# A change to a kernel

A Trainium2 kernel in raw Bass for eight cores. Each change is traced through the code before it is run; then its result is given, and at the end why.

## The inputs

From the reference program:

~~~python
kernel_name = 'mk_decoder_preln_d1_seqx_r4_3db0e2'
~~~

The reference program's inputs, by name, type and shape, before any split over the cores:

~~~text
x: float32 [8, 512, 512]
ctx_2048: float32 [8, 64, 512]
itok_BxS_0_1023: int32 [8, 512]
L0_attn_wq: float32 [512, 512]
L0_attn_wk: float32 [512, 256]
L0_attn_wv: float32 [512, 256]
L0_attn_wo: float32 [512, 512]
L0_xattn_W_kvc: float32 [512, 128]
L0_xattn_W_dq: float32 [512, 192]
L0_xattn_W_uq: float32 [192, 2048]
L0_xattn_W_qr: float32 [192, 1024]
L0_xattn_W_uk: float32 [128, 2048]
L0_xattn_W_kr: float32 [128, 64]
L0_xattn_W_uv: float32 [128, 2048]
L0_xattn_W_o: float32 [2048, 512]
L0_ffn_w_gate: float32 [2048, 512]
L0_ffn_w_up: float32 [2048, 512]
L0_ffn_w_down: float32 [512, 2048]
~~~

## The kernel

This version passes the check below. Parts that the changes do not touch are left out, as marked.

~~~python
from contextlib import ExitStack
import concourse.bass as bass
from concourse import mybir
P = 128
F32 = mybir.dt.float32
F32R = mybir.dt.float32r
BF16 = mybir.dt.bfloat16
F8 = mybir.dt.float8e4
I32 = mybir.dt.int32
ALU = mybir.AluOpType
ACT = mybir.ActivationFunctionType
AX = mybir.AxisListType
NCORES = 8
S, D = 512, 512
NT, KC = S // P, D // P
# ... lines 16 to 19 left out
F = 2048
FC, FG = F // P, F // 512
EPS = 1e-5
NEG = -1e30
MAGIC = 12582912.0
SELF_SCALE = float(HD) ** -0.5
X_SCALE = float(P + R) ** -0.5
C512 = float(D) ** -0.5
C2048 = float(F) ** -0.5
STACKED = 6 * 16
MAX_JOBS = [(8 * (n // 16) + 2 * (n % 4), n % 16 // 4, 2 + 2 * (n % 3)) for n in range(32)]
BESIDE = [("none",), ("values", 2, 0), ("values", 2, 1), ("values", 3, 0), ("values", 3, 1), ("none",), ("outputs", 0),
          ("none",), ("outputs", 1), ("none",), ("outputs", 2), ("none",), ("outputs", 3), ("none",), ("none",), ("none",),
          ("none",), ("outputs", 4), ("none",), ("outputs", 5), ("none",), ("outputs", 6), ("none",), ("outputs", 7),
          ("none",), ("none",), ("none",), ("none",), ("none",), ("none",), ("none",), ("none",)]
SIGNS_BESIDE = [13, 16, 24, 27]
SUMS_BESIDE = [15, 18, 26, 29]
MAXIMA_AT = 2
WEIGHED = [6, 0, 6, 0]
TOTAL_BANK = [0, 0, 5]
FRONT_BANK = [7, 6, 0, 7]
GATE_BANK = [1, 3, 1, 3]
UP_BANK = [[2, 4, 5, 6], [2, 4, 5, 6], [2, 0, 6, 2], [2, 0, 6, 7]]
HIDDEN_BANK = [[4, 5, 6, 7], [4, 5, 6, 7], [4, 5, 6, 7], [2, 3, 4, 5]]
DOWN_T_BANK = [[2, 3], [2, 3], [0, 6], [0, 6]]
DOWN_BANK = [1, 0, 1, 7]
SEMAPHORES = """
x_in0 x_in1 x_in2 x_in3 in_ident in_ctx in_wk in_wq in_wv in_rope in_wuk in_wuqT in_wuv in_wox0 in_wox1 in_wox2 in_wox3
# ... lines 48 to 54 stand in the diff
xt_lo low_half high_half hid_sum hid_diff had2_ps f2sc f2round f2int
f2int_tail f2intT_ps f2intT f2intT_tail down_ps y dve_step pool_step
""".split()
def block_kernel(nc, x, seg, ctxT, wq, wk, wv, wo, wkvc, wdq, wuqT, wqr, wuk, wkr2, wkrs2, wuv, wox,
                 gateT, upT, downT, had, rope_self, rope_cross, krope, iota, ident, out):
    ctx = ExitStack()
    with ctx:
        base, end = 16512, 229344
        at_byte = [base]
        def room(size):
            start = at_byte[0]
            at_byte[0] += (size + 31) // 32 * 32
            assert at_byte[0] <= end, at_byte[0] - end
            return start
        def place(name, shape, dt, offset=None):
            size = {F32: 4, F32R: 4, I32: 4, BF16: 2, F8: 1}[dt]
            for n in shape[1:]:
                size *= n
            return nc.alloc_sbuf_tensor_at(name, shape, dt, offset=room(size) if offset is None else offset)
        A_W = room(16384)
        wq_sb = place("wq_sb", [P, KC, D], F32, A_W)
        wk_sb = place("wk_sb", [P, KC, G * HD], F32, A_W + 8192)
        wv_sb = place("wv_sb", [P, KC, G * HD], F32, A_W + 12288)
        wo_sb = place("wo_sb", [P, KC, D], F32, A_W)
        wqr0 = place("wqr0", [QH, H * R], F32, A_W + 8192)
        wqr1 = place("wqr1", [QH, H * R], F32, A_W + 12288)
        A_ROT = room(16384)
        rot = place("rot", [P, 4, S], F32, A_ROT)
# ... lines 83 to 85 left out
        A_ROPE = room(4096)
        rope_sb = place("rope_sb", [P, 2, S], F32, A_ROPE)
        wdq_sb = place("wdq_sb", [P, KC, QC], F32, A_ROPE)
        ident_f = place("ident_f", [P, P], F32)
        ident_b = place("ident_b", [P, P], BF16)
        ones = place("ones", [P, P], F32)
        iota_sb = place("iota_sb", [P, LK], F32)
        maskt = place("maskt", [P, NT, LK], F32)
        mask_lo = place("mask_lo", [P, LK], F32)
        xcur = place("xcur", [P, NT, D], F32)
        seg_i = place("seg_i", [P, NT], I32)
        seg_f = place("seg_f", [P, NT], F32)
        seg_8 = place("seg_8", [P, NT], F32)
        stats = place("stats", [P, 12, 6], F32)
        mv = place("mv", [P, 12, 2], F32)
        vare = place("vare", [P, 12], F32)
        rstd = place("rstd", [P, 12], F32)
        mhalf = place("mhalf", [P, 1], F32)
        negmax = place("negmax", [P, NT, H], F32)
        negsplit = place("negsplit", [P, 2, NT, H], F32R)
        xmax = place("xmax", [P, NT, H], F32)
        xsum = place("xsum", [P, NT, H], F32)
        xrec = place("xrec", [P, NT, H], F32)
        fs = place("fs", [P, NT, 8], F32)
        f2s = place("f2s", [P, NT, 8], F32)
        gmax = place("gmax", [P, NT, FG], F32)
        wabs = place("wabs", [P, 3, 4], F32)
# ... lines 113 to 118 stand in the diff
        A_AK = room(8192)
        ak0 = place("ak0", [QH, H * LK], F32, A_AK)
        ak1 = place("ak1", [QH, H * LK], F32, A_AK + 4096)
        kd = place("kd", [P, 2, P], F32)
        A_ST = room(32768)
        wst = place("wst", [P, KC * F], F32, A_ST)
        gate_w = place("gate_w", [P, KC, F], F8)
        A_UP = room(8192)
        up_w = place("up_w", [P, KC, F], F8, A_UP)
        qs = place("qs", [P, H, S], F32R, A_Q)
        ks = place("ks", [P, G, S], F32R, A_K)
        vw = place("vw", [P, NT, G * HD], F32, A_V)
        pt = [place(f"pt{n}", [P, 1024], F32, A_P + 4096 * n if n < 4 else A_W + 8192 + 4096 * (n - 4)) for n in range(6)]
        parts1 = place("parts1", [P, 4, S], F32R, A_VP + 7168)
        psum = place("psum", [P, 2, 1024], F32, A_ROT + 8192)
        xT = place("xT", [P, KC, S], F32, A_XT)
        xq_hi = place("xq_hi", [P, KC, S], F32R, A_UP)
        xq_lo = place("xq_lo", [P, KC, S], F32R, A_AK)
        wq_hi = place("wq_hi", [P, KC, D], F32R, A_ST + 16384)
        wq_lo = place("wq_lo", [P, KC, D], F32R, A_ST + 24576)
        aT = place("aT", [P, KC, S], F32, A_XT)
        xn = place("xn", [P, 2, D], F32, A_XN)
        rows = place("rows", [H, S], F32R, A_XN)
        rcp = place("rcp", [P, S], F32, A_XN + 2048)
        vp = place("vp", [P, HP, D], F32, A_VP)
        ctxT_sb = place("ctxT_sb", [P, KC, LK], F32, A_VP)
        wkvc_sb = place("wkvc_sb", [P, KC, KVC], F32, A_VP + 1024)
# ... lines 146 to 179 left out
        fv2 = place("fv2", [P, F], F32, A_Q)
        f2q = place("f2q", [P, 2, F], BF16, A_VP)
        f2qT = place("f2qT", [P, FC, P], BF16, A_Q + 28672)
        ps = ctx.enter_context(nc.psum_tensor("ps", [P, 8, 512], F32))
        sems = {n: ctx.enter_context(nc.semaphore(n)) for n in SEMAPHORES}
        ternary_w = (gate_w, up_w, down_w)
# ... lines 186 to 197 left out
        def _(sp):
# ... lines 199 to 201 left out
            def load_ffn(n, quarters=range(4)):
                w = (gateT, upT, downT)[n].rearrange("(c p) n -> p c n", p=P)
                to = wst[:, :].rearrange("p (c n) -> p c n", n=w.shape[2])
                for quarter in quarters:
                    if n:
                        sp.wait_ge(sems["ternary"], 4 * n + quarter - 3)
                    c = slice(w.shape[1] // 4 * quarter, w.shape[1] // 4 * (quarter + 1))
                    load(f"in_ffn{quarter}", (to[:, c, :], w[:, c, :]))
# ... lines 210 to 273 left out
        def _(pe):
# ... lines 275 to 294 left out
            def project_keys(odd, half):
                pe.wait_ge(sems["xt"], 2 * half + 2)
                pe.wait_ge(sems["in_wk"], 16)
                q = slice(256 * half, 256 * half + 256)
# ... lines 299 to 304 left out
            def project(j):
                pe.wait_ge(sems["xq_lo"], 2)
                pe.wait_ge(sems["wq_lo" if j == 1 else "wq_lo2"], 1)
                for odd in range(2):
                    b = 2 + 2 * j + odd
                    take(b)
                    cols = slice((2 * j - 2 + odd) * P, (2 * j - 1 + odd) * P)
                    for c in range(KC):
                        mm = three_products(ps[:, b, :], wq_hi[:, c, cols], wq_lo[:, c, cols], xq_hi[:, c, :], xq_lo[:, c, :],
# ... lines 314 to 360 left out
            def sum_weights(n):
                pe.wait_ge(sems["wabs"], 4 * n + 4)
                b = TOTAL_BANK[n]
                take(b)
                pe.matmul(ps[:, b, 0:4], ones[:, :], wabs[:, n, :], start=True, stop=True).then_inc(sems["wtot_ps"], 1)
                reader[b] = ("wtot", n + 1)
# ... lines 367 to 412 left out
            def denominators(c, part=0, parts=1):
# ... lines 414 to 418 left out
                for strip in range(4):
                    cols = slice(512 * (strip % 2), 512 * (strip % 2) + 512)
                    p = pt[(8 * c + 2 * part + 2 + strip // 2) % 6][:, cols] if part else psum[:, strip // 2, cols]
# ... lines 422 to 452 left out
            def rope_queries(half):
# ... lines 454 to 456 left out
                for p in range(HP):
# ... lines 458 to 460 left out
                    q = slice(256 * half, 256 * half + 256)
                    cols = slice(p * P, (p + 1) * P)
                    for k in range(2):
                        mm = three_products(ps[:, b, 0:256], wqr_hi[k][:, cols], wqr_lo[k][:, cols], qc[k][:, q],
# ... lines 465 to 467 left out
            def cross_scores(t):
                pe.wait_ge(sems["ak_lo"], 2)
                q = slice(t * P, t * P + P)
                ql = slice((t % 2) * P, (t % 2) * P + P)
                for hb in range(2):
                    b = 4 + 2 * (t % 2) + hb
                    take(b)
                    cols = slice(512 * hb, 512 * hb + 512)
                    for k in range(2):
                        three_products(ps[:, b, :], qc[k][:, q], qc_lo[k][:, q], ak_hi[k][:, cols], ak_lo[k][:, cols], k == 0)
# ... lines 478 to 563 left out
            def ffn_down(t):
                if t == 0:
                    pe.wait_ge(sems["ternary"], 12)
# ... lines 567 to 601 left out
            for n in range(32):
# ... lines 603 to 608 left out
                elif work == "outputs":
                    values_to_outputs(which[0], which[0] % 2)
                elif n >= 28:
# ... lines 612 to 614 left out
            sum_weights(0)
# ... lines 616 to 618 left out
            scores(0)
            scores(1)
            for j in range(0, 2 * H, 2):
                if j + 2 == H:
                    pe.wait_ge(sems["rows_in"], 64)
                if j + 2 < 2 * H:
                    scores(j + 2)
                    scores(j + 3)
                if j == MAXIMA_AT:
                    maxima_to_rows(1)
                weigh(j // 8, j % 8 // 2)
                if j and j % 8 == 0:
                    denominators(j // 8 - 1)
                if j >= 2 * H - 4:
                    if j == 2 * H - 4:
                        denominators(KC - 1, 0, 3)
                    denominators(KC - 1, (j - 2 * H + 6) // 2, 3)
            pe.wait_ge(sems["in_wo"], 16)
            pe.wait_ge(sems["at"], KC - 1)
            for t in range(2):
                project_out(t, range(KC - 1))
            pe.wait_ge(sems["at"], KC)
            for t in range(2):
                project_out(t, (KC - 1,))
            for t in range(2, NT):
                project_out(t, range(KC))
            transposes_of_xn(4, 4)
# ... lines 646 to 657 stand in the diff
            rope_queries(1)
# ... lines 659 to 669 stand in the diff
            pe.wait_ge(sems["in_had"], 16)
            ffn_rotate(0)
            transposes_of_xn(9, FRONT_BANK[1])
            cross_out(3, range(4))
            pe.wait_ge(sems["ident_b"], 1)
            ffn_integers(0)
            ffn_rotate(1)
            cross_out(3, range(4, HP))
            pe.wait_ge(sems["ternary"], 8)
            for t in range(NT + 3):
                if t < NT:
                    ffn_gate_up(t, (0, 1))
                if t + 1 < NT:
                    ffn_integers(t + 1)
                if t + 2 < NT:
                    transposes_of_xn(8 + t + 2, FRONT_BANK[t + 2])
                if t < NT:
                    ffn_gate_up(t, (2, 3))
                if 2 <= t < NT + 2:
                    ffn_hidden_rotate(t - 2)
                if t + 2 < NT:
                    ffn_rotate(t + 2)
                if t >= 3:
                    ffn_down_transposes(t - 3, (1,) if t < NT + 2 else (0, 1))
                    ffn_down(t - 3)
        @block.scalar
        def _(act):
            def copy_out(name, k, to, b, cols=512):
                act.wait_ge(sems[name + "_ps"], k)
                act.copy(to, ps[0:to.shape[0], b, 0:cols]).then_inc(sems[name], 1)
            def evacuate_xt(n, b, to):
                act.wait_ge(sems["xt_ps"], n + 1)
                act.copy(to, ps[:, b, :].rearrange("p (c q) -> p c q", c=KC)).then_inc(sems["xt"], 1)
            def high_parts(j):
                act.wait_ge(sems["rope_c"], 2 * j + 2)
                if j == 2:
                    act.wait_ge(sems["stack0"], STACKED)
                for odd in range(2):
                    act.copy((parts1 if j == 1 else parts)[:, odd, :], rot[:, 2 * odd, :]).then_inc(sems["rope_h"], 1)
            def signs(n, quarter):
                act.wait_ge(sems[f"in_ffn{quarter}"], 16 * (n + 1))
                cols = slice(F * quarter, F * (quarter + 1))
                w = ternary_w[n][:, :, :].rearrange("p c n -> p (c n)")[:, cols]
                act.activation(w, wst[:, cols], ACT.Sign, saturate=False).then_inc(sems["signs"], 1)
            def sums(n, quarter):
                act.wait_ge(sems["signs"], 4 * n + quarter + 1)
# ... lines 716 to 724 stand in the diff
            def maxima(hg):
                act.wait_ge(sems["nmt_ps"], hg + 1)
                if hg:
                    act.wait_ge(sems["rows_in"], 32)
                act.copy(rows[:, :], ps[0:H, 0, :]).then_inc(sems["nmt"], 1)
            def exponentials(j):
                act.wait_ge(sems["st_ps"], j + 1)
                if j >= 6:
                    act.wait_ge(sems["pv"], (j - 6) // 2 + 1)
                    act.wait_ge(sems["high_sum" if j % 2 else "low_sum"], (j - 6) // 4 + 1)
                b0 = 2 + 2 * (j % 2)
                act.activation(pt[j % 6][:, :], ps[:, b0:b0 + 2, :].rearrange("p b q -> p (b q)"), ACT.Exp,
                               scale=SELF_SCALE).then_inc(sems["probs"], 1)
            def cross_exp(t):
                act.wait_ge(sems["centred"], t + 1)
                e = ex[:, t % 2, :, :].rearrange("p h k -> p (h k)")
                act.activation(e, e, ACT.Exp, scale=X_SCALE).then_inc(sems["xexp"], 1)
            def cross_evacuate(t):
                for hb in range(2):
                    act.wait_ge(sems["pt_ps"], 2 * t + hb + 1)
                    if t > 1:
                        act.wait_ge(sems["xo_ps"], t - 1)
                    act.copy(ptx[t % 2][:, 4 * hb:4 * hb + 4, :].rearrange("p c q -> p (c q)"), ps[:, hb, :]
                             ).then_inc(sems["ptx"], 1)
            def ffn_xt(t):
                if t:
                    act.wait_ge(sems["had_ps"], t)
                evacuate_xt(8 + t, FRONT_BANK[t], xT3[:, :, :])
            def ffn_round(t):
                act.wait_ge(sems["fsc"], t + 1)
                act.activation(fv[:, :], ps[:, FRONT_BANK[t], :], ACT.Copy, bias=MAGIC, scale=fs[:, t, 2:3]
# ... lines 756 to 759 left out
                act.activation(fq[:, :], fv[:, :], ACT.Copy, bias=-MAGIC).then_inc(sems["fint"], 1)
# ... lines 761 to 775 left out
            def ffn_round2(t):
                act.wait_ge(sems["f2sc"], t + 1)
                for half in range(2):
# ... lines 779 to 781 left out
                    cols = slice(1024 * half, 1024 * half + 1024)
                    act.activation(fv2[:, cols], ps[:, b0:b0 + 2, :].rearrange("p b q -> p (b q)"), ACT.Copy, bias=MAGIC,
                                   scale=f2s[:, t, 2:3]).then_inc(sems["f2round"], 1)
            def ffn_integers2(t):
                for half in range(2) if t < 2 else (1,):
                    cols = slice(1024 * half, 1024 * half + 1024)
# ... lines 788 to 790 left out
                    act.activation(f2q[:, t % 2, cols], fv2[:, cols], ACT.Copy, bias=-MAGIC).then_inc(sems["f2int"], 1)
# ... lines 792 to 800 left out
            for t in range(NT):
                q = slice(t * P, (t + 1) * P)
# ... lines 803 to 806 left out
            for half in range(2):
                cols = slice(256 * half, 256 * half + 256)
                act.copy(wq_hi[:, :, cols], wq_sb[:, :, cols]).then_inc(sems["wq_hi"], 1)
# ... lines 810 to 812 left out
            for half in range(2):
                copy_out("kT", half + 1, kT[:, 8 * half:8 * half + 8, :].rearrange("p h k -> p (h k)"), half)
            for half in range(2):
                for m in range(2):
                    copy_out("ak", 2 * half + m + 1, (ak0, ak1)[m][:, 512 * half:512 * half + 512], m)
                if half:
                    high_parts(2)
                copy_out("vT", half + 1, vT[:, 8 * half:8 * half + 8, :].rearrange("p h k -> p (h k)"), half)
            values(0)
            values(1)
            for n in range(32):
                work, *which = BESIDE[n]
                if work == "values" and which[1] == 1:
                    values(which[0])
                elif work == "outputs":
                    p = which[0]
                    if p == 0:
                        act.wait_ge(sems["kd"], 4)
                        act.wait_ge(sems["stack1"], STACKED)
                    copy_out("vo", p + 1, vp[:, p, :], p % 2)
                if n == 21:
                    maxima(0)
                elif n in SIGNS_BESIDE:
                    signs(0, SIGNS_BESIDE.index(n))
                elif n in SUMS_BESIDE:
                    sums(0, SUMS_BESIDE.index(n))
            for j in range(2 * H):
# ... lines 840 to 851 stand in the diff
                if half:
# ... lines 853 to 877 stand in the diff
            ffn_intT(0)
            ffn_round(1)
            for t in range(NT + 3):
                if t < NT:
                    ffn_silu(t, (0, 1))
                if t >= 3:
                    ffn_integers2(t - 3)
                if t + 1 < NT:
                    ffn_intT(t + 1)
                if t + 2 < NT:
                    ffn_xt(t + 2)
                if t < NT:
                    ffn_silu(t, (2, 3))
                if t + 2 < NT:
                    ffn_round(t + 2)
                if t >= 3:
                    ffn_int2T(t - 3)
                if 2 <= t < NT + 2:
                    ffn_round2(t - 2)
        @block.vector
        def _(dve):
            steps = [0]
            def step(ins):
                steps[0] += 1
                ins.then_inc(sems["dve_step"], 1)
            def settle():
                dve.wait_ge(sems["dve_step"], steps[0])
            def ln_stats(n, src):
                step(dve.bn_stats(stats[:, n, :], src))
                settle()
                dve.bn_aggr(mv[:, n, :], stats[:, n, :]).then_inc(sems["mv"], 1)
            def ln_normalise(n, src):
                dve.wait_ge(sems["rstd"], n + 1)
                if n > 1:
                    dve.wait_ge(sems["xt_ps"], n - 1)
                dve.tensor_scalar(xn[:, n % 2, :], src, mv[:, n, 0:1], rstd[:, n:n + 1], ALU.subtract, ALU.mult
                                  ).then_inc(sems["xn"], 1)
            def context_keys():
                dve.wait_ge(sems["kr_ps"], 1)
                for n in range(2):
                    for v in range(2):
                        last = dve.tensor_tensor(ktmp[:, 2 * v + n, :], ps[:, 1, n * LK:(n + 1) * LK],
                                                 krope_sb[:, 2 * v + n, :], ALU.mult)
                last.then_inc(sems["kr"], 1)
                dve.wait_ge(sems["kr"], 1)
                dve.wait_ge(sems["kd_zero"], 1)
                for v in range(2):
                    for u in range(2):
                        q = slice(64 * u, 64 * u + 64)
                        dve.tensor_tensor(kd[q, v, q], ktmp[q, 2 * v, :], ktmp[q, 2 * v + 1, :], ALU.add
                                          ).then_inc(sems["kd"], 1)
            def thresholds(n):
                dve.wait_ge(sems["wtot_ps"], n + 1)
                dve.tensor_reduce(wsum[:, n:n + 1], ps[:, TOTAL_BANK[n], 0:4], AX.X, ALU.add).then_inc(sems["wtot"], 1)
# ... lines 932 to 944 stand in the diff
                for v in (0, 2, 1, 3):
                    dve.wait_ge(sems["proj"], 2 * j + v % 2 + 1)
                    dve.tensor_tensor(rot[:, v, :], ps[:, 2 + 2 * j + v % 2, :], rope_sb[:, (v + v // 2) % 2, :],
                                      ALU.mult).then_inc(sems["rope_m"], 1)
            def combine(j):
                dve.wait_ge(sems["rope_m"], 4 * j + 4)
                dve.tensor_tensor(rot[:, 0, :], rot[:, 0, :], rot[:, 1, :], ALU.subtract).then_inc(sems["rope_c"], 1)
                dve.tensor_tensor(rot[:, 2, :], rot[:, 2, :], rot[:, 3, :], ALU.add).then_inc(sems["rope_c"], 1)
            def low_parts(j):
                to = parts1 if j == 1 else parts
                for odd in range(2):
                    dve.wait_ge(sems["rope_h"], 2 * j + odd + 1)
                    dve.tensor_tensor(to[:, 2 + odd, :], rot[:, 2 * odd, :], to[:, odd, :].bitcast(F32),
                                      ALU.subtract).then_inc(sems["rope_l"], 1)
            def maximum(n):
                h, t, b0 = MAX_JOBS[n]
                dve.wait_ge(sems["smax_ps"], n + 1)
                dve.tensor_reduce(negmax[:, t, h:h + 2], ps[:, b0:b0 + 2, :], AX.X, ALU.max, negate=True
                                  ).then_inc(sems["smax"], 1)
            def split_maxima(hg):
                dve.wait_ge(sems["smax"], 16 * (hg + 1))
                m = negmax[:, :, 8 * hg:8 * hg + 8]
                step(dve.tensor_copy(negsplit[:, hg, :, 0:8], m))
                settle()
                dve.tensor_tensor(negsplit[:, hg, :, 8:16], m, negsplit[:, hg, :, 0:8].bitcast(F32), ALU.subtract
                                  ).then_inc(sems["nms"], 1)
            def sum_probabilities(n):
                first, second = (pt[(4 * n + m) % 6][:, :] for m in (1, 3))
                total = psum[:, 1, :]
                if n % 2:
                    dve.wait_ge(sems["probs"], 4 * n + 2)
                    dve.wait_ge(sems["high_sum"], n)
                    step(dve.tensor_tensor(total, total, first, ALU.add))
                    dve.wait_ge(sems["probs"], 4 * n + 4)
                    settle()
                    dve.tensor_tensor(total, total, second, ALU.add).then_inc(sems["high_sum"], 1)
# ... lines 981 to 986 left out
                dve.tensor_tensor(total, first, second, ALU.add).then_inc(sems["high_sum"], 1)
            def normalise_heads(c):
# ... lines 989 to 993 left out
                step(dve.reciprocal(rcp[:, :], ps[:, b + 1, :]))
                settle()
                dve.tensor_tensor(aT[:, c, :], ps[:, b, :], rcp[:, :], ALU.mult).then_inc(sems["at"], 1)
            def rotate_queries(half):
# ... lines 998 to 1001 left out
                for p in range(HP):
                    m = HP * half + p
                    dve.wait_ge(sems["xr_ps"], m + 1)
                    q = slice(256 * half, 256 * half + 256)
                    dve.tensor_tensor(xc[:, p, :], ps[:, m % 4, 0:256], ropex_sb[:, 0, q], ALU.mult)
                    dve.tensor_tensor(xs[:, p, :], ps[:, m % 4, 0:256], ropex_sb[:, 1, q], ALU.mult
                                      ).then_inc(sems["xcs"], 1)
            def latent_low(half):
                for m in range(2):
                    dve.wait_ge(sems["qc"], 2 * half + m + 1)
                    q = slice(256 * half, 256 * half + 256)
# ... lines 1013 to 1022 left out
            def mask_and_centre(t):
# ... lines 1024 to 1030 left out
                dve.tensor_tensor(e, ps[:, b0:b0 + 2, :].rearrange("p b (h k) -> p (b h) k", k=LK),
                                  maskt[:, t:t + 1, :].broadcast_to([P, H, LK]), ALU.add).then_inc(sems["masked"], 1)
                dve.wait_ge(sems["masked"], t + 1)
                step(dve.tensor_reduce(xmax[:, t, :], e, AX.X, ALU.max))
# ... lines 1035 to 1037 left out
            def denominators(t):
                dve.wait_ge(sems["xexp"], t + 1)
                step(dve.tensor_reduce(xsum[:, t, :], ex[:, t % 2, :, :], AX.X, ALU.add))
                settle()
                dve.reciprocal(xrec[:, t, :], xsum[:, t, :]).then_inc(sems["xden"], 1)
            def residual2(t):
                dve.wait_ge(sems["xo_ps"], t + 1)
                dve.tensor_tensor(xcur[:, t, :], ps[:, 2 + t % 2, :], xcur[:, t, :], ALU.add).then_inc(sems["x2"], 1)
# ... lines 1046 to 1050 left out
            def ffn_scales(t):
                dve.wait_ge(sems["had_ps"], t + 1)
                step(dve.tensor_reduce(fs[:, t, 0:1], ps[:, FRONT_BANK[t], :], AX.X, ALU.max, apply_absolute_value=True))
                settle()
                step(dve.tensor_scalar(fs[:, t, 1:2], fs[:, t, 0:1], C512, EPS, ALU.mult, ALU.max))
                settle()
                step(dve.reciprocal(fs[:, t, 4:5], fs[:, t, 1:2]))
                for w in range(2):
                    step(dve.tensor_scalar(fs[:, t, 5 + w:6 + w], fs[:, t, 1:2], wsc[:, w:w + 1], 1.0 / 127.0,
                                           ALU.mult, ALU.mult))
                settle()
                dve.tensor_scalar(fs[:, t, 2:3], fs[:, t, 4:5], 127.0 * C512, None, ALU.mult).then_inc(sems["fsc"], 1)
                if t:
                    dve.wait_ge(sems["fintT_ps"], t)
                dve.tensor_scalar(gdiag[:, :], ident_f[:, :], fs[:, t, 5:6], None, ALU.mult).then_inc(sems["gdiag"], 1)
            def ffn_xt_low(t):
                dve.wait_ge(sems["xt"], 8 + t + 1)
                dve.tensor_tensor(xT3_lo[:, :, :].rearrange("p c q -> p (c q)"), ps[:, FRONT_BANK[t], :],
                                  xT3[:, :, :].bitcast(F32).rearrange("p c q -> p (c q)"), ALU.subtract
                                  ).then_inc(sems["xt_lo"], 1)
            def scaled_gate(t, g):
                n = FG * t + g
                dve.wait_ge(sems["gate_ps"], n + 1)
                if n > 1:
                    dve.wait_ge(sems["silu"], n - 1)
                dve.tensor_tensor(sg[:, n % 2, :].rearrange("p (u q) -> p u q", u=4),
                                  ps[:, GATE_BANK[g], :].rearrange("p (u q) -> p u q", u=4),
                                  gsc[:, t % 2:t % 2 + 1, :].broadcast_to([P, 4, P]), ALU.mult).then_inc(sems["sg"], 1)
            def hidden(t, g):
                n = FG * t + g
                dve.wait_ge(sems["silu"], n + 1)
# ... lines 1082 to 1087 stand in the diff
                if level == 0:
                    dve.wait_ge(sems["hid"], FG * t + FG)
                else:
                    settle()
                src, dst = (hid[t % 3], hid_b[t % 2]) if level % 2 == 0 else (hid_b[t % 2], hid[t % 3])
                a, b = (w[:, FC // 2:FC, :].rearrange("p (r u m) q -> p r u (m q)", u=2, m=1 << level) for w in (src, dst))
                step(dve.tensor_tensor(b[:, :, 0, :], a[:, :, 0, :], a[:, :, 1, :], ALU.add))
                last = dve.tensor_tensor(b[:, :, 1, :], a[:, :, 0, :], a[:, :, 1, :], ALU.subtract)
                if level == 2:
                    last.then_inc(sems["high_half"], 1)
                else:
                    step(last)
            def hidden_sums(t):
                dve.wait_ge(sems["low_half"], t + 1)
                dve.wait_ge(sems["high_half"], t + 1)
                a = hid_b[t % 2]
                dve.tensor_tensor(hid[t % 3][:, 0:FC // 2, :], a[:, 0:FC // 2, :], a[:, FC // 2:FC, :], ALU.add
                                  ).then_inc(sems["hid_sum"], 1)
            def ffn_maxima2(t):
                for g in range(FG):
                    dve.wait_ge(sems["had2_ps"], FG * t + g + 1)
                    step(dve.tensor_reduce(gmax[:, t, g:g + 1], ps[:, HIDDEN_BANK[t][g], :], AX.X, ALU.max,
                                           apply_absolute_value=True))
            def ffn_scales2(t):
                settle()
                step(dve.tensor_reduce(f2s[:, t, 0:1], gmax[:, t, :], AX.X, ALU.max))
                settle()
                step(dve.tensor_scalar(f2s[:, t, 3:4], f2s[:, t, 0:1], fs[:, t, 6:7], C2048, ALU.mult, ALU.mult))
                settle()
                step(dve.tensor_scalar(f2s[:, t, 1:2], f2s[:, t, 3:4], EPS, None, ALU.max))
                settle()
                step(dve.reciprocal(f2s[:, t, 4:5], f2s[:, t, 1:2]))
                step(dve.tensor_scalar(f2s[:, t, 5:6], f2s[:, t, 1:2], wsc[:, 2:3], 1.0 / 127.0, ALU.mult, ALU.mult))
                settle()
                dve.tensor_scalar(f2s[:, t, 2:3], f2s[:, t, 4:5], fs[:, t, 6:7], 127.0 * C2048, ALU.mult, ALU.mult
                                  ).then_inc(sems["f2sc"], 1)
            def ffn_integers2(t):
                dve.wait_ge(sems["f2round"], 2 * t + 1)
                dve.wait_ge(sems["f2intT_ps"], 2 * t - 2)
                dve.tensor_scalar(f2q[:, t % 2, 0:1024], fv2[:, 0:1024], MAGIC, None, ALU.subtract
# ... lines 1128 to 1133 left out
            def ffn_out(t):
                dve.wait_ge(sems["down_ps"], t + 1)
                dve.scalar_tensor_tensor(xcur[:, t, :], ps[:, DOWN_BANK[t], :], f2s[:, t, 5:6], xcur[:, t, :],
                                         ALU.mult, ALU.add).then_inc(sems["y"], 1)
# ... lines 1138 to 1143 left out
            for half in range(2):
                q = slice(256 * half, 256 * half + 256)
# ... lines 1146 to 1153 left out
            combine(0)
            low_parts(0)
            rotate(1)
            combine(1)
            low_parts(1)
            context_keys()
            rotate(2)
            for n in range(32):
                maximum(n)
                if n % 16 == 15:
                    split_maxima(n // 16)
            thresholds(0)
            ternary(0, 0)
            ternary(0, 1)
            for n in range(2 * KC - 1):
                sum_probabilities(n)
                if n in (0, 3):
                    ternary(0, 2 + n // 3)
                if n and n % 2 == 0:
                    normalise_heads(n // 2 - 1)
            normalise_heads(KC - 1)
            for t in range(NT):
                dve.wait_ge(sems["wo_ps"], t + 1)
                dve.tensor_tensor(xcur[:, t, :], ps[:, t + 2, :], xcur[:, t, :], ALU.add).then_inc(sems["x1"], 1)
                dve.wait_ge(sems["x1"], t + 1)
                ln_stats(4 + t, xcur[:, t, :])
                if t:
# ... lines 1181 to 1204 stand in the diff
            ffn_ln(0)
            residual2(1)
# ... lines 1207 to 1221 stand in the diff
            for t in range(NT + 3):
                if t < NT:
                    scaled_gate(t, 0)
                    if t == 0:
                        ffn_ln(3)
                    scaled_gate(t, 1)
# ... lines 1228 to 1235 stand in the diff
                if t < NT:
                    scaled_gate(t, 2)
                if 1 <= t <= NT:
# ... lines 1239 to 1246 stand in the diff
                    high_level(t - 1, 2)
                if t + 2 < NT:
                    ffn_scales(t + 2)
                if t < NT:
                    hidden(t, 3)
                if t in (2, 4):
                    ffn_maxima2(t - 2)
                    ffn_scales2(t - 2)
                if 1 <= t <= NT:
                    hidden_sums(t - 1)
                if t in (3, 5):
                    ffn_maxima2(t - 2)
                    ffn_scales2(t - 2)
                if t >= 5:
                    ffn_int2T(t - 3)
                if 4 <= t < NT + 2:
                    ffn_integers2(t - 2)
                if t >= 3:
                    ffn_out(t - 3)
        @block.gpsimd
        def _(pool):
            steps = [0]
            def step(ins):
                steps[0] += 1
                ins.then_inc(sems["pool_step"], 1)
            def settle():
                pool.wait_ge(sems["pool_step"], steps[0])
            def rsqrt(n):
                pool.wait_ge(sems["mv"], n + 1)
                step(pool.tensor_scalar(vare[:, n:n + 1], mv[:, n, 1:2], EPS, None, ALU.add))
                settle()
# ... lines 1278 to 1283 stand in the diff
            pool.wait_ge(sems["wq_hi"], 2)
            pool.tensor_tensor(wq_lo[:, :, 256:512], wq_sb[:, :, 256:512], wq_hi[:, :, 256:512].bitcast(F32), ALU.subtract
                               ).then_inc(sems["wq_lo2"], 1)
            pool.wait_ge(sems["in_seg"], 16)
            pool.wait_ge(sems["in_iota"], 16)
            step(pool.tensor_copy(seg_f[:, :], seg_i[:, :]))
            settle()
            step(pool.tensor_scalar(seg_8[:, :], seg_f[:, :], -8.0, None, ALU.add))
            settle()
            for t in range(NT):
                pool.tensor_scalar(maskt[:, t, :], iota_sb[:, :], seg_f[:, t:t + 1], NEG, ALU.is_gt, ALU.mult)
                step(pool.tensor_scalar(mask_lo[:, :], iota_sb[:, :], seg_8[:, t:t + 1], NEG, ALU.is_lt, ALU.mult))
                settle()
                last = pool.tensor_tensor(maskt[:, t, :], maskt[:, t, :], mask_lo[:, :], ALU.add)
                if t < NT - 1:
                    step(last)
                    settle()
            last.then_inc(sems["maskt"], 1)
            pool.wait_ge(sems["maskt"], 1)
            pool.memset(ks[96:98, :, :].bitcast(F32), 1.0).then_inc(sems["ks_ones"], 1)
            pool.wait_ge(sems["ks_ones"], 1)
            pool.wait_ge(sems["rope_m"], 12)
            pool.tensor_tensor(rot[:, 0, :], rot[:, 0, :], rot[:, 1, :], ALU.subtract).then_inc(sems["rope_c"], 1)
            pool.tensor_tensor(rot[:, 2, :], rot[:, 2, :], rot[:, 3, :], ALU.add).then_inc(sems["rope_c"], 1)
            for odd in range(2):
                pool.wait_ge(sems["rope_h"], 5 + odd)
                pool.tensor_tensor(parts[:, 2 + odd, :], rot[:, 2 * odd, :], parts[:, odd, :].bitcast(F32),
# ... lines 1311 to 1313 left out
            def sum_probabilities(n):
                first, second = (pt[(4 * n + m) % 6][:, :] for m in (0, 2))
                total = psum[:, 0, :]
                if n % 2:
                    pool.wait_ge(sems["probs"], 4 * n + 1)
                    pool.wait_ge(sems["low_sum"], n)
                    step(pool.tensor_tensor(total, total, first, ALU.add))
                    pool.wait_ge(sems["probs"], 4 * n + 3)
                    settle()
                    pool.tensor_tensor(total, total, second, ALU.add).then_inc(sems["low_sum"], 1)
# ... lines 1324 to 1329 left out
                pool.tensor_tensor(total, first, second, ALU.add).then_inc(sems["low_sum"], 1)
# ... lines 1331 to 1343 left out
            def normalise(t):
                pool.wait_ge(sems["xden"], t + 1)
                e = ex[:, t % 2, :, :]
                pool.tensor_tensor(e, e, xrec[:, t, :].unsqueeze(2).broadcast_to([P, H, LK]), ALU.mult
# ... lines 1348 to 1353 left out
            def low_half(t):
                pool.wait_ge(sems["hid"], FG * t + 2)
                for level in range(3):
# ... lines 1357 to 1361 left out
                    step(pool.tensor_tensor(b[:, :, 0, :], a[:, :, 0, :], a[:, :, 1, :], ALU.add))
# ... lines 1363 to 1365 left out
                    else:
                        step(last)
# ... lines 1368 to 1423 left out
~~~

## The check

Each version is built for the chip and then run in the instruction-level simulator with its race detector on. The run must end, and the outputs must be finite and agree with the reference within bounds. A version can fail by a data race, a semaphore race, a deadlock, NaN or inf, wrong values, a read of memory that it has not written, or a refusal by the build. The simulator fills memory that was never written with NaN and refuses most reads of bytes that still belong to an earlier tile.

## Change 1, to the kernel above

~~~diff
--- before.py
+++ after.py
@@ -48,7 +48,7 @@
 in_iota in_seg in_wo in_wdq in_wqr in_rope_x in_had in_ffn0 in_ffn1 in_ffn2 in_ffn3 stack0 stack1 stack2 rows_in store
 const_ones xq_hi xq_lo wq_hi wq_lo wq_lo2 kd_zero ident_b mv rstd xn xt_ps xt proj v_ps vw rope_m rope_c rope_h rope_l
 kv_ps kv kr_ps kr kd kT_ps kT vT_ps vT ak_ps ak vo_ps vo
-signs wabs wtot_ps wtot ternary
+signs magic wabs wtot_ps wtot scaled ternary
 smax_ps smax nms nmt_ps nmt st_ps probs low_sum high_sum pv den at wo_ps x1
 dq_ps qc qc_lo wqr_hi wqr_lo ak_hi ak_lo vp_hi vp_lo xr_ps xcs sc_ps masked centred xexp xden xprob pt_ps ptx ptx_lo xo_ps x2 maskt ks_ones
 had_ps fsc gdiag fround fint fintT_ps fintT gate_ps up_ps sg silu hid
@@ -113,6 +113,8 @@
         wsum = place("wsum", [P, 3], F32)
         wsc = place("wsc", [P, 3], F32)
         wthr = place("wthr", [P, 3], F32)
+        winv = place("winv", [P, 3], F32)
+        unmagic = place("unmagic", [P, 1], F32)
         kvT = place("kvT", [P, LK], F32)
         A_Q, A_K, A_V, A_P, A_XT, A_XN = (room(n) for n in (32768, 16384, 4096, 16384, 8192, 4096))
         A_VP = room(16384)
@@ -646,12 +648,12 @@
             transposes_of_xn(5, 5)
             pe.wait_ge(sems["in_wdq"], 16)
             latent_queries(0)
+            sum_weights(1)
             transposes_of_xn(6, 4)
             transposes_of_xn(7, 5)
             pe.wait_ge(sems["in_wqr"], 32)
             rope_queries(0)
             latent_queries(1)
-            sum_weights(1)
             pe.wait_ge(sems["kd"], 4)
             cross_scores(0)
             cross_scores(1)
@@ -659,11 +661,11 @@
             cross_scores(2)
             cross_transposes(0)
             cross_scores(3)
+            sum_weights(2)
             cross_transposes(1)
             cross_out(0)
             cross_out(1)
             cross_transposes(2)
-            sum_weights(2)
             cross_transposes(3)
             transposes_of_xn(8, FRONT_BANK[0])
             cross_out(2)
@@ -716,9 +718,20 @@
                 cols = slice(F * quarter, F * (quarter + 1))
                 act.activation(wst[:, cols], wst[:, cols], ACT.Abs, accum_out=wabs[:, n, quarter:quarter + 1]
                                ).then_inc(sems["wabs"], 1)
-            def signs_and_sums(n, quarter):
-                signs(n, quarter)
-                sums(n, quarter)
+            def magnitudes(n, quarter):
+                act.wait_ge(sems[f"in_ffn{quarter}"], 16 * (n + 1))
+                cols = slice(F * quarter, F * (quarter + 1))
+                w = ternary_w[n][:, :, :].rearrange("p c n -> p (c n)")[:, cols]
+                act.activation(w, wst[:, cols], ACT.Abs, saturate=False, accum_out=wabs[:, n, quarter:quarter + 1]
+                               ).then_inc(sems["wabs"], 1)
+            def rounded_signs(n, quarter):
+                act.wait_ge(sems["scaled"], 4 * n + quarter - 3)
+                act.wait_ge(sems["wabs"], 4 * n + quarter + 1)
+                if n == 1 and quarter == 0:
+                    act.wait_ge(sems["magic"], 1)
+                cols = slice(F * quarter, F * (quarter + 1))
+                w = ternary_w[n][:, :, :].rearrange("p c n -> p (c n)")[:, cols]
+                act.activation(w, wst[:, cols], ACT.Sign, bias=unmagic[:, :], saturate=False).then_inc(sems["ternary"], 1)
             def values(t):
                 act.wait_ge(sems["v_ps"], t + 1)
                 act.copy(vw[:, t, :], ps[:, t % 2, 0:G * HD]).then_inc(sems["vw"], 1)
@@ -840,12 +853,13 @@
                 exponentials(j)
                 if j == MAXIMA_AT + 3:
                     maxima(1)
-            signs_and_sums(1, 0)
-            signs_and_sums(1, 1)
+            magnitudes(1, 0)
+            magnitudes(1, 1)
             act.wait_ge(sems["in_wqr"], 32)
             for m in range(2):
                 act.copy(wqr_hi[m][:, :], (wqr0, wqr1)[m][:, :]).then_inc(sems["wqr_hi"], 1)
-            signs_and_sums(1, 2)
+            magnitudes(1, 2)
+            magnitudes(1, 3)
             for half in range(2):
                 for t in (2 * half, 2 * half + 1):
                     evacuate_xt(4 + t, 4 + t % 2, xT[:, :, t * P:(t + 1) * P])
@@ -853,25 +867,30 @@
                     act.wait_ge(sems["wo_ps"], NT)
                     for m in range(2):
                         act.copy(ak_hi[m][:, :], (ak0, ak1)[m][:, :]).then_inc(sems["ak_hi"], 1)
-                    signs_and_sums(1, 3)
                 for m in range(2):
                     act.wait_ge(sems["dq_ps"], 2 * half + m + 1)
                     act.copy(qc[m][:, 256 * half:256 * half + 256], ps[0:QH, 6 + m, 0:256]).then_inc(sems["qc"], 1)
             for p in range(HP):
+                if p % 2 == 0:
+                    rounded_signs(1, p // 2)
                 act.copy(vp_hi[:, p, :], vp[:, p, :]).then_inc(sems["vp_hi"], 1)
             act.wait_ge(sems["den"], KC)
-            signs_and_sums(2, 0)
+            magnitudes(2, 0)
             cross_exp(0)
-            signs_and_sums(2, 1)
+            magnitudes(2, 1)
             cross_exp(1)
-            signs_and_sums(2, 2)
+            magnitudes(2, 2)
+            magnitudes(2, 3)
             cross_evacuate(0)
             cross_evacuate(1)
             cross_exp(2)
-            signs_and_sums(2, 3)
             cross_exp(3)
+            rounded_signs(2, 0)
             cross_evacuate(2)
+            rounded_signs(2, 1)
             cross_evacuate(3)
+            rounded_signs(2, 2)
+            rounded_signs(2, 3)
             ffn_xt(0)
             ffn_xt(1)
             ffn_round(0)
@@ -932,13 +951,21 @@
                 dve.wait_ge(sems["wtot"], n + 1)
                 step(dve.tensor_scalar(wsc[:, n:n + 1], wsum[:, n:n + 1], 1.0 / (F * D), EPS, ALU.mult, ALU.max))
                 settle()
-                step(dve.tensor_scalar(wthr[:, n:n + 1], wsc[:, n:n + 1], 0.5, None, ALU.mult))
+                if n:
+                    step(dve.reciprocal(winv[:, n:n + 1], wsc[:, n:n + 1]))
+                else:
+                    step(dve.tensor_scalar(wthr[:, n:n + 1], wsc[:, n:n + 1], 0.5, None, ALU.mult))
                 settle()
             def ternary(n, quarter):
                 cols = slice(F * quarter, F * (quarter + 1))
                 w = ternary_w[n][:, :, :].rearrange("p c n -> p (c n)")[:, cols]
                 dve.scalar_tensor_tensor(w, wst[:, cols], wthr[:, n:n + 1], w, ALU.is_gt, ALU.mult, saturate=False
                                          ).then_inc(sems["ternary"], 1)
+            def scaled(n, quarter):
+                cols = slice(F * quarter, F * (quarter + 1))
+                dve.wait_ge(sems["wabs"], 4 * n + 4)
+                dve.tensor_scalar(wst[:, cols], wst[:, cols], winv[:, n:n + 1], MAGIC, ALU.mult, ALU.add
+                                  ).then_inc(sems["scaled"], 1)
             def rotate(j):
                 if j:
                     dve.wait_ge(sems["rope_l"], 2 * j)
@@ -1082,6 +1109,8 @@
                 dve.wait_ge(sems["up_ps"], n + 1)
                 if t > 2 and g == 0:
                     dve.wait_ge(sems["had2_ps"], FG * (t - 2))
+                elif t == 2 and g == 0:
+                    dve.wait_ge(sems["ternary"], 12)
                 dve.tensor_tensor(hid[t % 3][:, 4 * g:4 * g + 4, :].rearrange("p u q -> p (u q)"), sgate[:, n % 2, :],
                                   ps[:, UP_BANK[t][g], :], ALU.mult).then_inc(sems["hid"], 1)
             def high_level(t, level):
@@ -1181,24 +1210,25 @@
                     ln_normalise(4 + t - 1, xcur[:, t - 1, :])
             ln_normalise(7, xcur[:, 3, :])
             latent_low(0)
+            thresholds(1)
+            for quarter in range(4):
+                scaled(1, quarter)
             rotate_queries(0)
             latent_low(1)
-            thresholds(1)
-            for quarter in range(2):
-                ternary(1, quarter)
             mask_and_centre(0)
-            ternary(1, 2)
             rotate_queries(1)
             denominators(0)
             mask_and_centre(1)
             denominators(1)
-            ternary(1, 3)
             cross_low(0)
             mask_and_centre(2)
             cross_low(1)
             mask_and_centre(3)
+            thresholds(2)
+            scaled(2, 0)
             denominators(2)
             denominators(3)
+            scaled(2, 1)
             residual2(0)
             ffn_stats(0)
             cross_low(2)
@@ -1207,15 +1237,14 @@
             ffn_stats(1)
             cross_low(3)
             ffn_ln(1)
+            scaled(2, 2)
             ffn_xt_low(0)
-            thresholds(2)
-            ternary(2, 0)
             residual2(2)
             ffn_stats(2)
             ffn_scales(0)
             ffn_xt_low(1)
             ffn_ln(2)
-            ternary(2, 1)
+            scaled(2, 3)
             ffn_scales(1)
             residual2(3)
             ffn_stats(3)
@@ -1228,8 +1257,6 @@
                 if 1 <= t <= NT:
                     high_level(t - 1, 0)
                 if t < NT:
-                    if t == 0:
-                        ternary(2, 3)
                     hidden(t, 0)
                 if t + 2 < NT:
                     ffn_xt_low(t + 2)
@@ -1239,8 +1266,6 @@
                     high_level(t - 1, 1)
                 if t < NT:
                     hidden(t, 1)
-                    if t == 0:
-                        ternary(2, 2)
                     scaled_gate(t, 3)
                     hidden(t, 2)
                 if 1 <= t <= NT:
@@ -1278,6 +1303,7 @@
                 pool.tensor_tensor(rstd[:, n:n + 1], vare[:, n:n + 1], mhalf[:, :], ALU.pow).then_inc(sems["rstd"], 1)
             pool.memset(ones[:, :], 1.0).then_inc(sems["const_ones"], 1)
             step(pool.memset(mhalf[:, :], -0.5))
+            pool.memset(unmagic[:, :], -MAGIC).then_inc(sems["magic"], 1)
             pool.memset(kd[:, :, :], 0.0).then_inc(sems["kd_zero"], 1)
             for t in range(NT):
                 rsqrt(t)
~~~

### Trace

1. The hunks, in diff order.
- Semaphore list: adds `magic` and `scaled`.
- Buffers: adds `winv` [P,3] F32 and `unmagic` [P,1] F32.
- PE: `sum_weights(1)` (bank 0) moves before `transposes_of_xn(6, 4)`. `sum_weights(2)` (bank 5) moves between `cross_scores(3)` and `cross_transposes(1)`.
- ACT definitions: `signs_and_sums` is replaced by `magnitudes` (Abs into `ternary_w[n]`, sum into `wabs`) and `rounded_signs` (Sign of `wst` plus `unmagic`, increments `ternary`).
- ACT schedule: `magnitudes(1, *)`, `rounded_signs(1, *)` in the `vp_hi` loop, `magnitudes(2, *)`, and `rounded_signs(2, *)` around `cross_evacuate(2)` and `(3)`, all before `ffn_xt(0)`.
- DVE definitions: reciprocal into `winv` for n > 0, new `scaled` rewriting `wst` in place, and a `ternary` 12 wait in `hidden(2, 0)`.
- DVE schedule: `scaled(1, *)` after `latent_low(0)`. `scaled(2, 0..3)` are spread out, the last after `ffn_ln(2)`. The old `ternary(1, *)` and `ternary(2, *)` calls are gone.
- Pool: one memset of `unmagic`.

2. Space and names. Each new buffer rounds to 32 bytes, so growth is 64 bytes, and the full total cannot be formed. `unmagic` is written by `pool.memset(unmagic[:, :], -MAGIC).then_inc(sems["magic"], 1)`, and the first reader executes `act.wait_ge(sems["magic"], 1)` at n = 1, quarter 0. `winv` is written by a `step`, followed by `settle()`, before any `scaled`. Both are covered. A [P,1] bias pointer is a legal ACTIVATE operand by the Trainium skill's page "ScalarE: Activation LUTs".

3. Is the arithmetic the same function? `scaled` makes w/scale + 12582912, which rounds to an integer in fp32, and Sign of the value minus MAGIC gives -1, 0 or 1. Magnitude above 0.5 gives nonzero, which matches the old threshold at 0.5·scale. `magnitudes` leaves `wst` signed, as `scaled` needs, and its Abs output in `ternary_w[n]` is later overwritten by `rounded_signs` after `wabs >= 4n+q+1`. That closes.

4. Are the counts for n = 1 right? `wabs` reaches 4 from `sums` and 8 from `magnitudes(1, *)`. `sum_weights(1)` waits for 8, and ACT issues all four before its evacuation of transposes 4 to 7. `scaled(1, q)` also waits for 8. `rounded_signs(1, q)` waits for `scaled` at 4+q-3 = 1..4 and increments `ternary` to 5..8. The printed load wait for n = 2 is 4·2+q-3 = 5..8, so a quarter of `wst` is reloaded only after its Sign has read it.

5. Can DVE and ACT race on `ternary`? DVE gives the first four. `magnitudes(1, 3)` waits for `in_ffn3` at 32, and that load waited for `ternary >= 4`, so ACT's first increment follows the fourth DVE one. The handover is ordered.

6. Does the early `sum_weights(1)` block? Its predecessors need nothing from later work. Bank 0 is next wanted by `rope_queries(0)`, whose reader `("wtot", 2)` comes from `thresholds(1)`, and DVE issues that before `rotate_queries(0)`. `thresholds(1)` follows `latent_low(0)`, which needs only the first `latent_queries`. ACT's `rounded_signs(1, *)` then find `scaled` satisfied by DVE work that waits for no later ACT instruction. No cycle here.

7. Does the early `sum_weights(2)` block? It needs `wabs` 12 and bank 5. ACT issues `magnitudes(2, 3)` after `cross_exp(1)`, which needs `centred` 2 and so `mask_and_centre(1)`. Bank 5 holds `cross_scores(2)`, whose reader is `mask_and_centre(2)`. That call stands behind `cross_low(0)`, which needs `cross_transposes(0)` and `cross_evacuate(0)`. Both precede the point in question on their queues. `cross_low(1)`, which needs `cross_transposes(1)`, comes after `mask_and_centre(2)`. No cycle appears. The body of `take` and the order of loads on SP are left out, so nothing more is claimed there.

8. Now n = 2 on ACT, one wait at a time.
- `rounded_signs(2, 0)` waits for `scaled` 5. DVE issues `scaled(2, 0)` after `mask_and_centre(3)` and `thresholds(2)`, and ACT has already issued what those need, `cross_evacuate(1)` among it.
- `rounded_signs(2, 1)` waits for `scaled` 6, after `denominators(3)`, which needs `xexp` 4 from `cross_exp(3)`. That is earlier on ACT.
- `rounded_signs(2, 2)` waits for `scaled` 7, after `cross_low(3)` and `ffn_ln(1)`. `cross_low(3)` needs `cross_evacuate(3)`, earlier on ACT.
All three can be met.

9. What does `rounded_signs(2, 3)` need? `act.wait_ge(sems["scaled"], 4 * n + quarter - 3)` gives 8+3-3 = 8. `scaled` has eight increments in total, four from n = 1 and four from n = 2, so 8 requires `scaled(2, 3)` itself. The DVE order is `scaled(2, 2)`, `ffn_xt_low(0)`, `residual2(2)`, `ffn_stats(2)`, `ffn_scales(0)`, `ffn_xt_low(1)`, `ffn_ln(2)`, `scaled(2, 3)`.

10. What does `ffn_xt_low(0)` need? `dve.wait_ge(sems["xt"], 8 + t + 1)` is `xt >= 9`. `xt` is raised by `evacuate_xt`, one per n. Tiles 0 to 7 give 8, and the ninth is `evacuate_xt(8 + t, ...)` inside `ffn_xt(0)`. On ACT the printed order is `rounded_signs(2, 2)`, `rounded_signs(2, 3)`, `ffn_xt(0)`. Could the initial evacuations, partly left out, supply a ninth? The wait's meaning is that `xT3` holds tile 8, and `ffn_xt_low(0)` subtracts exactly that data, so a ninth from elsewhere would have broken this wait in the passing code. The cycle closes: ACT stands at `scaled >= 8` before `ffn_xt(0)`, and DVE stands at `xt >= 9` before `scaled(2, 3)`.

11. A second path confirms it. `ffn_scales(0)` also precedes `scaled(2, 3)` and waits for `had_ps` 1 from `ffn_rotate(0)`, the PE product of the evacuated tile 8. It too depends on `ffn_xt(0)`. In the old order DVE did the last ternary quarters and ACT never waited for them before `ffn_xt(0)`, so this edge is new. Both queues are in order, so no schedule avoids it.

12. The remaining places. `hidden(2, 0)` waits for `ternary` 12, which would be reached if ACT got through its n = 2 signs. The placements of `hid`, `hid_b` and `down_w` are left out, so overlap with `wst` or with early `magnitudes(2, 3)` output is not judged. The printed waits around `wst` show no unordered access before the stall.

13. Forecast: the cycle in steps 9 and 10 is certain on every schedule. An earlier race could only sit in unseen placements. The run should stop with ACT at `rounded_signs(2, 3)` and DVE at `ffn_xt_low(0)`, a deadlock.

Verdict before the run: it deadlocks (chance of passing: 3 in 100).

### Result

The version deadlocked.

~~~text
DeadlockException: Deadlock detected!
simulate(): machine quiescent with 27 timeline(s) still parked — deadlock:
  core 0 I-1393: parked on SemWait { wait: SyncWait { sync_type: semaphore, id: 223, ant_name: Some("xt_lo"), wait_mode: sem_ge_imm, wait_value: Some(1), wait_reg: None }, receive_overhead_ns: 12 }
  core 0 I-2629: parked on SemWait { wait: SyncWait { sync_type: semaphore, id: 171, ant_name: Some("scaled"), wait_mode: sem_ge_imm, wait_value: Some(8), wait_reg: None }, receive_overhead_ns: 4 }
  core 0 I-267: parked on SemWait { wait: SyncWait { sync_type: semaphore, id: 237, ant_name: Some("y"), wait_mode: sem_ge_imm, wait_value: Some(1), wait_reg: None }, receive_overhead_ns: 0 }
  core 0 I-3191: parked on SemWait { wait: SyncWait { sync_type: semaphore, id: 145, ant_name: Some("xt"), wait_mode: sem_ge_imm, wait_value: Some(9), wait_reg: None }, receive_overhead_ns: 7 }
[cut]
~~~

## Trying a fix

Steps 9 and 10 found this: I-2629, waiting for `scaled` 8, is `rounded_signs(2, 3)`, and I-3191, waiting for `xt` 9, is `ffn_xt_low(0)`. The misplaced line is `scaled(2, 3)`. It must precede `ffn_xt_low(0)`, and `wabs` 12 already permits that. The message is cut.

~~~diff
--- before.py
+++ after.py
@@ -1239,4 +1239,5 @@
             ffn_ln(1)
             scaled(2, 2)
+            scaled(2, 3)
             ffn_xt_low(0)
             residual2(2)
@@ -1245,5 +1246,4 @@
             ffn_xt_low(1)
             ffn_ln(2)
-            scaled(2, 3)
             ffn_scales(1)
             residual2(3)
~~~

`scaled` reaches 8 before DVE waits for `xt` 9, so ACT passes `rounded_signs(2, 3)` and reaches `ffn_xt(0)`. The eight increments and their order stay the same, and no space is added. The moved call needs only `wabs` 12. The remaining risk is a race that the stall hid: left-out placements decide whether early writes to `down_w`, or later writes over `wst`, meet an unordered access. Chance of passing: 80 in 100.

The patched version passed the check.

The run confirms that the deadlock is gone and that no stall or race hidden behind it was reported; the patched version was not run on a chip. The patch cures the fault and keeps the whole change. It gives up only the late place of `scaled(2, 3)`: on DVE, `ffn_xt_low(0)` now stands behind it. That `scaled(2, 3)` must precede `ffn_xt_low(0)` holds only while ACT's order stays as it is: moving ACT's `rounded_signs(2, 3)` behind `ffn_xt(1)` is another place to mend.

## Why change 1 failed

The rule comes from the code's waits together with the in-order queues of ACT and DVE, which the Trainium skill's page "PSUM — Partial Sum Buffer" calls strict FIFO: a wait must not stand before work that its own increment needs. Before the change DVE made the last product for n = 2 in `ternary(2, quarter)`, and no printed ACT wait before `ffn_xt(0)` needed it.

A chip would hang as well: the waits are real semaphore waits that no order of execution can satisfy. The chip was not run.

The trace in hindsight. The forecast was right, and steps 9 and 10 decided it. Step 6 holds where it names bank 0: the bank choice in `rope_queries` is left out, but its reader `rotate_queries` reads `ps[:, m % 4, 0:256]`, which is bank 0 for m = 0. Step 7 has one false clause, "Both precede the point in question on their queues": on ACT, `cross_evacuate(0)` stands after `magnitudes(2, 3)`, which `sum_weights(2)` waits for. No cycle follows, because no printed ACT wait from there through `cross_evacuate(0)` needs `sum_weights(2)`. The count in step 9 holds. Step 10 argued past the left-out ACT evacuations, and the message's wait on `xt` settles that doubt. Steps 7 and 12 rested partly on the left-out `take`, SP order and placements; the patched version's pass leaves no stall or reported race there.

To carry over. When a wait is added to an in-order engine queue or moved on it, or its producer is moved, compute the wait value, find the producer's place on the other queue, and check whether anything up to that producer waits, directly or through a further queue, for work that stands behind the wait.
